# Attention denominators: how the odd pair's inverses are moved between partitions for each group of heads, and the semaphore that reports it

A Trainium2 kernel in raw Bass, reviewed for correctness before it was run.

## The reference

~~~python
import numpy as np
import jax
import jax.numpy as jnp
def _softmax(x, axis=-1):
    return jax.nn.softmax(x, axis=axis)
def _gelu(x):
    return jax.nn.gelu(x, approximate=True)
def _silu(x):
    return jax.nn.silu(x)
def _sigmoid(x):
    return jax.nn.sigmoid(x)
def _layernorm(x, axis=-1, eps=1e-05):
    m = jnp.mean(x, axis=axis, keepdims=True)
    v = jnp.var(x, axis=axis, keepdims=True)
    return (x - m) / jnp.sqrt(v + eps)
def _scatter_add(tgt, idx, src, axis=0):
    return tgt.at[idx].add(src)
def _segment_sum(src, seg, n):
    return jax.ops.segment_sum(src, seg, n)
kernel_name = 'mk_seq_postln_d1_jaxref_r4_ce4fcf'
def setup_inputs(seed: int=0):
    np.random.seed(seed)
    _w = jnp.asarray
    def _L0_attn_setup():
        import jax, jax.numpy as jnp
        import numpy as np
        B, N, D = (2, 512, 256)
        H, FD, HD = (16, 16, 64)
        ENC = 128
        EPS = 1e-12
        RD = 4.0
        RRD = 2.0
        R2 = float(np.sqrt(2.0))
        def taylor_exp(x):
            x2 = (x[..., :, None] * x[..., None, :]).reshape(*x.shape[:-1], FD * FD) / R2
            return jnp.concatenate([jnp.ones_like(x[..., :1]), x / RRD, x2 / RD], axis=-1)
        key = jax.random.key(seed)
        ks = jax.random.split(key, 7)
        s = 1.0 / np.sqrt(D)
        x = jax.random.normal(ks[0], (B, N, D), dtype=jnp.float32)
        Wq = jax.random.normal(ks[1], (H * FD, D), dtype=jnp.float32) * s
        Wk = jax.random.normal(ks[2], (H * FD, D), dtype=jnp.float32) * s
        Wv = jax.random.normal(ks[3], (H * HD, D), dtype=jnp.float32) * s
        Wk_enc = jax.random.normal(ks[4], (H * FD, D), dtype=jnp.float32) * s
        Wv_enc = jax.random.normal(ks[5], (H * HD, D), dtype=jnp.float32) * s
        Wout = jax.random.normal(ks[6], (D, H * HD), dtype=jnp.float32) * s
        return {'x': x, 'Wq': Wq, 'Wk': Wk, 'Wv': Wv, 'Wk_enc': Wk_enc, 'Wv_enc': Wv_enc, 'Wout': Wout}
    _L0_attn_in = _L0_attn_setup()
    def _L0_ffn_setup():
        import jax, jax.numpy as jnp
        import numpy as np
        E, H, I = (8, 256, 1024)
        B, S = (4, 512)
        key = jax.random.key(seed)
        k0, k1, k2, k3 = jax.random.split(key, 4)
        s = 0.02
        return {'hidden_states': jax.random.normal(k0, (B, S, H), dtype=jnp.float32), 'w1': jax.random.normal(k1, (E, H, I), dtype=jnp.float32) * s, 'b1': jnp.zeros((E, I), dtype=jnp.float32), 'w2': jax.random.normal(k2, (E, I, H), dtype=jnp.float32) * s, 'b2': jnp.zeros((E, H), dtype=jnp.float32), 'wr': jax.random.normal(k3, (H, E), dtype=jnp.float32) * s, 'br': jnp.zeros((E,), dtype=jnp.float32)}
    _L0_ffn_in = _L0_ffn_setup()
    _d = {'L0_attn_x': _L0_attn_in['x'], 'L0_attn_Wq': _L0_attn_in['Wq'], 'L0_attn_Wk': _L0_attn_in['Wk'], 'L0_attn_Wv': _L0_attn_in['Wv'], 'L0_attn_Wk_enc': _L0_attn_in['Wk_enc'], 'L0_attn_Wv_enc': _L0_attn_in['Wv_enc'], 'L0_attn_Wout': _L0_attn_in['Wout'], 'L0_ffn_w1': _L0_ffn_in['w1'], 'L0_ffn_b1': _L0_ffn_in['b1'], 'L0_ffn_w2': _L0_ffn_in['w2'], 'L0_ffn_b2': _L0_ffn_in['b2'], 'L0_ffn_wr': _L0_ffn_in['wr'], 'L0_ffn_br': _L0_ffn_in['br']}
    _x0 = _d['L0_attn_x']
    _d['L0_attn_x'] = jax.random.normal(jax.random.fold_in(jax.random.key(seed), 1), (8, 512, 256), dtype=_x0.dtype)
    del _x0
    return _d
def reference(L0_attn_x, L0_attn_Wq, L0_attn_Wk, L0_attn_Wv, L0_attn_Wk_enc, L0_attn_Wv_enc, L0_attn_Wout, L0_ffn_w1, L0_ffn_b1, L0_ffn_w2, L0_ffn_b2, L0_ffn_wr, L0_ffn_br):
    def _L0_attn_ref(x, Wq, Wk, Wv, Wk_enc, Wv_enc, Wout):
        import jax, jax.numpy as jnp
        import numpy as np
        B, N, D = (2, 512, 256)
        H, FD, HD = (16, 16, 64)
        ENC = 128
        EPS = 1e-12
        RD = 4.0
        RRD = 2.0
        R2 = float(np.sqrt(2.0))
        def taylor_exp(x):
            x2 = (x[..., :, None] * x[..., None, :]).reshape(*x.shape[:-1], FD * FD) / R2
            return jnp.concatenate([jnp.ones_like(x[..., :1]), x / RRD, x2 / RD], axis=-1)
        b, n, _ = x.shape
        q = (x @ Wq.T).reshape(b, n, H, FD).transpose(0, 2, 1, 3)
        k = (x @ Wk.T).reshape(b, n, H, FD).transpose(0, 2, 1, 3)
        v = (x @ Wv.T).reshape(b, n, H, HD).transpose(0, 2, 1, 3)
        x_enc = x[:, :ENC]
        k_enc = (x_enc @ Wk_enc.T).reshape(b, ENC, H, FD).transpose(0, 2, 1, 3)
        v_enc = (x_enc @ Wv_enc.T).reshape(b, ENC, H, HD).transpose(0, 2, 1, 3)
        k_enc_f = taylor_exp(k_enc)
        q_f = taylor_exp(q)
        k_f = taylor_exp(k)
        A_qk = jnp.einsum('bhnd,bhmd->bhnm', q_f, k_f)
        A_qk = jnp.tril(A_qk)
        y1 = jnp.einsum('bhnm,bhme->bhne', A_qk, v)
        A_qk2 = jnp.einsum('bhnd,bhmd->bhnm', q_f, k_enc_f)
        y2 = jnp.einsum('bhnm,bhme->bhne', A_qk2, v_enc)
        k_state = k_enc_f.sum(axis=2, keepdims=True) + jnp.cumsum(k_f, axis=2)
        z = 1.0 / ((q_f * k_state).sum(axis=-1) + EPS)
        out = (y1 + y2) * z[..., None]
        out = out.transpose(0, 2, 1, 3).reshape(b, n, H * HD)
        return out @ Wout.T
    def _L0_ffn_ref(hidden_states, w1, b1, w2, b2, wr, br):
        import jax, jax.numpy as jnp
        import numpy as np
        E, H, I = (8, 256, 1024)
        B, S = (4, 512)
        b, s, h = hidden_states.shape
        x = hidden_states.reshape(-1, h)
        logits = x @ wr + br
        probs = jax.nn.softmax(logits, axis=-1)
        top_p, top_i = jax.lax.top_k(probs, 2)
        gate = top_p[:, 0] / (top_p[:, 0] + top_p[:, 1])
        top1 = top_i[:, 0]
        out = jnp.zeros_like(x)
        n_experts = w1.shape[0]
        for e in range(n_experts):
            hmid = jax.nn.gelu(x @ w1[e] + b1[e], approximate=False)
            hout = hmid @ w2[e] + b2[e]
            mask = top1 == e
            out = out + jnp.where(mask[:, None], hout * gate[:, None], 0.0)
        return out.reshape(b, s, h)
    x = L0_attn_x
    x = _layernorm(x + _L0_attn_ref(x, L0_attn_Wq, L0_attn_Wk, L0_attn_Wv, L0_attn_Wk_enc, L0_attn_Wv_enc, L0_attn_Wout), axis=-1)
    x = _layernorm(x + _L0_ffn_ref(x, L0_ffn_w1, L0_ffn_b1, L0_ffn_w2, L0_ffn_b2, L0_ffn_wr, L0_ffn_br), axis=-1)
    return x
_drawn_inputs = setup_inputs
def setup_inputs(seed=0):
    import zlib
    import numpy as np
    out = dict(_drawn_inputs(seed))
    spreads = {'L0_ffn_b1': (0.0, 0.409), 'L0_ffn_b2': (0.0, 0.1), 'L0_ffn_br': (0.0, 0.1)}
    factors = {}
    for name, (base, spread) in spreads.items():
        noise = np.random.default_rng([zlib.crc32(name.encode()), seed]).standard_normal(out[name].shape)
        drawn = base * np.exp(spread * noise) if base else spread * noise
        out[name] = jnp.asarray(drawn.astype(out[name].dtype))
    for name, factor in factors.items():
        out[name] = (out[name] * factor).astype(out[name].dtype)
    return out
~~~

## The kernel before

This version passed the check below.

Parts that the change does not touch are left out, as marked.

~~~python
from contextlib import ExitStack
import numpy as np
import concourse.bass as bass
from concourse import mybir
F32 = mybir.dt.float32
F32R = mybir.dt.float32r
BF16 = mybir.dt.bfloat16
I32 = mybir.dt.int32
ALU = mybir.AluOpType
ACT = mybir.ActivationFunctionType
AX = mybir.AxisListType
P = 128
B, N, D = 8, 512, 256
H, FD, HD = 16, 16, 64
NT = N // P
KD = D // P
PAIRS = H // 2
PM = 4
NK = N + P
E, I = 8, 1024
TOK = B * N
TT = TOK // P
IC = I // P
SLOTS = TT + E - 1
CQ = float(1.0 / (4.0 * np.sqrt(2.0)))
HALF_ROOT = float(np.sqrt(0.5))
EPS_Z, EPS_LN = 1e-12, 1e-5
SKIP = 2 * TOK
BLOCKS = [(NT, 0, 0), (0, 0, 512), (1, 128, 1024), (3, 384, 1408), (2, 256, 1536)]
HALVES = [(0, 1024), (1024, 1792)]
XP = 8
ONES = 32
GROUPS = PAIRS // 2
ATT = 4
X_HEADS = (5, 6, 7, 7, 10, 11, 14, 15)
RING = 2
U_Q, U_K, U_KE, U_V, U_HEAD = 0, 1, 2, 3, 8
USES = U_HEAD + 2 * H
def attention_and_experts(nc, xT_in, x_in, wqk_in, wv_in, wo_in, w1_in, b1_in, w2_in, b2_in, wr_in, br_in, out):
    ybuf = nc.dram_tensor("attention_rows", [TOK + 1, D], F32).ap()
    with ExitStack() as ctx:
        def sem(name):
            return ctx.enter_context(nc.semaphore(name))
        logits = ctx.enter_context(nc.sbuf_tensor("logits", [P, TT, E], F32))
        ident = ctx.enter_context(nc.sbuf_tensor("ident", [P, P], F32))
        attention(nc, sem, xT_in, x_in, wqk_in, wv_in, wo_in, wr_in, br_in, ybuf, logits, ident)
        experts(nc, sem, w1_in, b1_in, w2_in, b2_in, ybuf, logits, ident, out)
def attention(nc, sem, xT_in, x_in, wqk_in, wv_in, wo_in, wr_in, br_in, ybuf, logits, ident):
    with ExitStack() as ctx:
        def sb(name, shape, dt=F32):
            return ctx.enter_context(nc.sbuf_tensor(name, shape, dt))
        def ps(name, shape):
            return ctx.enter_context(nc.psum_tensor(name, shape, F32))
        wqk_h, wqk_l = sb("wqk_h", [P, 3, KD, D], F32R), sb("wqk_l", [P, 3, KD, D], F32R)
        wv_h, wv_l = sb("wv_h", [P, 2, KD, I], F32R), sb("wv_l", [P, 2, KD, I], F32R)
        wo = sb("wo", [P, PAIRS, D])
        wr = sb("wr", [P, KD, E])
        br = sb("br", [P, E])
        xh, xl = sb("xh", [P, KD, N], F32R), sb("xl", [P, KD, N], F32R)
        qh, ql = sb("qh", [P, 2, N], F32R), sb("ql", [P, 2, N], F32R)
        kh, kl = sb("kh", [P, 2, NK], F32R), sb("kl", [P, 2, NK], F32R)
        qop = sb("qop", [P, RING, 2, N], F32R)
        kop = sb("kop", [P, RING, NK], F32R)
        raw = sb("raw", [P, 2, 1792])
        weights_h, weights_l = sb("weights_h", [P, 2, 1792], F32R), sb("weights_l", [P, 2, 1792], F32R)
        values_h = sb("values_h", [P, NT + 1, H, HD + ONES], F32R)
        values_l = sb("values_l", [P, NT + 1, H, HD], F32R)
        att = sb("att", [P, ATT, N])
        denoms = sb("denoms", [P, 2, N])
        inverse = sb("inverse", [P, N])
        y = sb("y", [P, NT, D])
        xT = y[:, :, :].rearrange("p t d -> p (t d)").rearrange("p (k n) -> p k n", k=KD)
        xrow = raw[:, 1, 0:1024].rearrange("p (t d) -> p t d", t=NT)
        yT = sb("yT", [P, NT * KD, P])
        stats = sb("stats", [P, NT, 6])
        mv = sb("mv", [P, NT, 2])
        eps, minus_half = sb("y_eps", [P, 1]), sb("y_minus_half", [P, 1])
        rstd = sb("rstd", [P, NT])
        zrow = denoms[0:1, 0, 0:D]
        slot = [ps("slot0", [P, 1024]), ps("slot1", [P, 1024])]
        osum = [ps("osum0", [P, N]), ps("osum1", [P, N])]
        ysum = ps("ysum", [P, NT * D])
        w_loaded = [sem("w_loaded0"), sem("w_loaded1")]
        small_loaded = sem("small_loaded")
        w_split = sem("w_split")
        consts = sem("consts")
        zeroed = sem("zeroed")
        masks = sem("masks")
        xT_loaded, xrow_loaded = sem("xT_loaded"), sem("xrow_loaded")
        x_split = sem("x_split")
        slot_full = sem("slot_full")
        slot_free = [sem("slot_free0"), sem("slot_free1")]
        qk_hi, qk_lo = sem("qk_hi"), sem("qk_lo")
        op_ready = [sem(f"op_ready{i}") for i in range(RING)]
        v_hi = sem("v_hi")
        squared, masked, parts = sem("squared"), sem("masked"), sem("parts")
        w_hi = [sem("w_hi0"), sem("w_hi1")]
        o_full, copied, divided, att_used = sem("o_full"), sem("copied"), sem("divided"), sem("att_used")
        inverted, spread = sem("inverted"), sem("spread")
        moved, moved_act = sem("moved"), sem("moved_act")
        y_step, rstd_step, y_ready = sem("y_step"), sem("rstd_step"), sem("y_ready")
        turned, yT_ready = sem("turned"), sem("yT_ready")
        logits_full, logits_read = sem("logits_full"), sem("logits_read")
        y_stored = sem("y_stored")
        pool_passed, dve_passed, sp_passed = sem("pool_passed"), sem("dve_passed"), sem("sp_passed")
        CHUNKS = [(0, 0), (0, 1), (0, 2), (1, 0), (1, 1), (1, 2), (1, 3)]
        STEPS = 1 + 2 * NT
        FREED = U_HEAD // 2
        def use(it, u):
            return it * USES + u
        def batches(eng, body):
            body(0, True, False)
            with eng.Fori(1, B - 1) as it:
                body(it, False, False)
            body(B - 1, False, True)
        block = ctx.enter_context(nc.Block())
        @block.sync
        def _(sp):
            sp.dma_start(xT[:, :, :], xT_in[0]).then_inc(xT_loaded, 16)
            for n, (kind, c) in enumerate(CHUNKS):
                if n >= 2:
                    sp.wait_ge(w_split, 2 * (n - 1))
                src = wqk_in[:, c, :] if kind == 0 else wv_in[:, c, :]
                sp.dma_start(raw[:, n % 2, 0:src.shape[1]], src).then_inc(w_loaded[n % 2], 16)
            sp.dma_start(wo[:, :, :], wo_in).then_inc(small_loaded, 16)
            sp.dma_start(wr[:, :, :], wr_in).then_inc(small_loaded, 16)
            sp.dma_start(br[:, :], br_in.partition_broadcast(P)).then_inc(small_loaded, 16)
            sp.wait_ge(zeroed, 2)
            sp.dma_start(ybuf[0:1, :], zrow).then_inc(small_loaded, 16)
            def body(it, first, last):
                sp.wait_ge(qk_hi, it * 3 + 3)
                sp.wait_ge(qk_lo, it * 3 + 3)
                for p in range(PAIRS):
                    m, r = p // PM, 32 * (p % PM)
                    if p >= RING:
                        sp.wait_ge(slot_full, use(it, U_HEAD + 4 * (p - RING) + 4))
                    elif not first:
                        sp.wait_ge(slot_full, use(it, U_HEAD + 4 * (p - RING + PAIRS) + 4) - USES)
                    for c in range(4):
                        sp.dma_start(kop[32 * c:32 * c + 32, p % RING, :].bitcast(F32),
                                     (kh, kl, kh, kl)[c][r:r + 32, m, :].bitcast(F32)).then_inc(op_ready[p % RING], 16)
                        for s in range(0, 32, FD):
                            sp.dma_start(qop[32 * c + s:32 * c + s + FD, p % RING, s // FD, :].bitcast(F32),
                                         (qh, ql, ql, qh)[c][r + s:r + s + FD, m, :].bitcast(F32))\
                                .then_inc(op_ready[p % RING], 16)
                    if p == 1 and not first:
                        store(it - 1)
                    if p == 2 and not last:
                        if not first:
                            sp.wait_ge(y_stored, it * 16)
                            sp.sem_inc(sp_passed, 1)
                            sp.wait_ge(turned, it)
                        sp.dma_start(xT[:, :, :], xT_in[it + 1]).then_inc(xT_loaded, 16)
                sp.wait_ge(parts, it * (2 * H) + 2 * H)
                sp.dma_start(xrow[:, :, :], x_in[it]).then_inc(xrow_loaded, 16)
            def store(it):
                sp.wait_ge(y_ready, it * NT + NT)
                sp.dma_start(ybuf[1:TOK + 1, :].rearrange("(b t p) d -> b p t d", p=P, t=NT)[it],
                             y[:, :, :]).then_inc(y_stored, 16)
            batches(sp, body)
            store(B - 1)
            sp.wait_ge(y_stored, 16 * B)
            sp.wait_ge(small_loaded, 64)
        @block.gpsimd
        def _(pool):
            pool.memset(zrow, 0.0).then_inc(zeroed, 1)
            pool.memset(qop[:, :, :, :].bitcast(F32), 0.0).then_inc(zeroed, 1)
            pool.memset(ident[:, :], 0.0).then_inc(masks, 1)
            pool.memset(values_h[:, :, :, HD:HD + ONES].bitcast(F32), 1.0).then_inc(consts, 1)
            pool.memset(eps[:, :], EPS_LN).then_inc(masks, 1)
            pool.memset(minus_half[:, :], -0.5).then_inc(masks, 1)
            pool.wait_ge(masks, 3)
            pool.affine_select(out=ident[:, :], in_=ident[:, :], compare_op=ALU.not_equal, fill=1.0, base=0,
                               pattern=[[-1, P]], channel_multiplier=1).then_inc(consts, 1)
            def split_x(b, n):
                if n == 0:
                    pool.wait_ge(xT_loaded, b * 16 + 16)
                    pool.sem_inc(pool_passed, 1)
                    if not (isinstance(b, int) and b == 0):
                        pool.wait_ge(slot_full, use(b, U_HEAD) - USES)
                        pool.sem_inc(pool_passed, 1)
                k, c = n * KD // XP, n % (XP // KD) * (KD * N // XP)
                cols = slice(c, c + KD * N // XP)
                pool.tensor_copy(xh[:, k, cols], xT[:, k, cols]).then_inc(x_split, 1)
                pool.wait_ge(x_split, b * (2 * XP) + (2 * n + 1))
                pool.tensor_tensor(xl[:, k, cols], xT[:, k, cols], xh[:, k, cols].bitcast(F32),
                                   ALU.subtract).then_inc(x_split, 1)
            for n in range(XP):
                split_x(0, n)
            def deviation(b):
                pool.wait_ge(y_step, b * STEPS + STEPS)
                pool.tensor_tensor(rstd[:, :], mv[:, :, 1], eps[:, :].to_broadcast([P, NT]),
                                   ALU.add).then_inc(rstd_step, 1)
                pool.wait_ge(rstd_step, b * 2 + 1)
                pool.tensor_tensor(rstd[:, :], rstd[:, :], minus_half[:, :].to_broadcast([P, NT]),
                                   ALU.pow).then_inc(rstd_step, 1)
            def body(it, first, last):
                def cut(k, a, blocks):
                    w = raw[:, k, a:a + blocks * P].rearrange("p (b c) -> p b c", b=blocks)
                    pool.affine_select(out=w, in_=w, compare_op=ALU.is_ge, fill=-0.5, base=0,
                                       pattern=[[0, blocks], [1, P]], channel_multiplier=-1).then_inc(masked, 1)
                def divide(p):
                    g = p // 2
                    if p % 2 == 0:
                        pool.wait_ge(spread, it * (3 * GROUPS) + (3 * g + 3))
                        by = inverse[:, :]
                    else:
                        by = denoms[:, g % 2, :]
                        if g == GROUPS - 1:
                            pool.wait_ge(moved_act, it * 2 + 2)
                        else:
                            pool.wait_ge(moved, it * (32 * (GROUPS - 1)) + (32 * g + 32))
                    pool.tensor_tensor(att[:, p % ATT, :], att[:, p % ATT, :], by, ALU.mult).then_inc(divided, 1)
                if not first:
                    deviation(it - 1)
                for h in range(H):
                    pool.wait_ge(squared, it * (2 * H) + (2 * h + 1))
                    pool.sem_inc(pool_passed, 1)
                    cut(h % 2, 512, 1)
                    if h in (8, 12):
                        divide((h - 8) // 2)
                    pool.wait_ge(squared, it * (2 * H) + (2 * h + 2))
                    pool.sem_inc(pool_passed, 1)
                    cut(h % 2, 1024, 1)
                    cut(h % 2, 1408, 2)
                    if h in (9, 13):
                        divide((h - 7) // 2)
                    for n in range(XP):
                        if X_HEADS[n] == h and not last:
                            split_x(it + 1, n)
                divide(PAIRS - 4)
                divide(PAIRS - 3)
                divide(PAIRS - 2)
                divide(PAIRS - 1)
            batches(pool, body)
            deviation(B - 1)
        @block.scalar
        def _(act):
            def body(it, first, last):
                def square(h, half):
                        a, b = HALVES[half]
                        u = U_HEAD + 2 * h + half
                        act.wait_ge(slot_full, use(it, u) + 1)
                        if h >= 2 or not first:
                            act.wait_ge(parts, it * (2 * H) + (2 * h - 3 + half))
                        act.activation(raw[:, h % 2, a:b], slot[half][:, 0:b - a], ACT.Square,
                                       bias=HALF_ROOT).then_inc(squared, 1)
                def high_weights(h):
                    a, b = HALVES[1]
                    act.wait_ge(masked, it * (3 * H) + (3 * h + 3))
                    if h >= 2 or not first:
                        act.wait_ge(o_full, it * H + (h - 1))
                    act.activation(weights_h[:, h % 2, a:b], raw[:, h % 2, a:b], ACT.Identity,
                                   bias=0.5).then_inc(w_hi[1], 1)
                def copy_sums(h):
                    p, g, r = h // 2, h // 4, HD * (h % 2)
                    act.wait_ge(o_full, it * H + (h + 1))
                    if p >= ATT or not first:
                        act.wait_ge(att_used, it * PAIRS + (p - ATT + 1))
                    act.activation(att[r:r + HD, p % ATT, :], osum[h % 2][0:HD, :], ACT.Copy).then_inc(copied, 1)
                    if g >= 2 or not first:
                        act.wait_ge(divided, it * PAIRS + (2 * g - 2))
                    r += ONES * (p % 2)
                    act.activation(denoms[r:r + ONES, g % 2, :], osum[h % 2][HD:HD + ONES, :],
                                   ACT.Identity, bias=EPS_Z).then_inc(copied, 1)
                act.wait_ge(slot_full, use(it, U_Q) + 1)
                act.activation(qh[:, :, :], slot[0][:, :].rearrange("p (m n) -> p m n", m=2), ACT.Copy,
                               scale=CQ).then_inc(qk_hi, 1)
                act.wait_ge(slot_full, use(it, U_K) + 1)
                act.activation(kh[:, :, 0:N], slot[1][:, :].rearrange("p (m n) -> p m n", m=2),
                               ACT.Copy).then_inc(qk_hi, 1)
                act.wait_ge(slot_full, use(it, U_KE) + 1)
                act.activation(kh[:, :, N:NK], slot[0][:, 0:2 * P].rearrange("p (m n) -> p m n", m=2),
                               ACT.Copy).then_inc(qk_hi, 1)
                for t in range(NT + 1):
                    if t == 1 and not first:
                        spread_inverses(it - 1, GROUPS - 1)
                    act.wait_ge(slot_full, use(it, U_V + t) + 1)
                    if t == 0 and not first:
                        act.wait_ge(o_full, it * H)
                    act.activation(values_h[:, t, :, 0:HD],
                                   slot[(U_V + t) % 2][:, :].rearrange("p (h d) -> p h d", h=H),
                                   ACT.Copy).then_inc(v_hi, 1)
                for h in range(H):
                    if h >= 3:
                        copy_sums(h - 3)
                    square(h, 0)
                    if h >= 1:
                        high_weights(h - 1)
                    square(h, 1)
                    if h in (7, 11, 15):
                        spread_inverses(it, (h - 7) // 4)
                copy_sums(H - 3)
                high_weights(H - 1)
                copy_sums(H - 2)
                copy_sums(H - 1)
            def spread_inverses(b, g):
                act.wait_ge(inverted, b * GROUPS + (g + 1))
                if g > 0 or not (isinstance(b, int) and b == 0):
                    act.wait_ge(divided, b * PAIRS + (2 * g - 1))
                src = denoms[:, g % 2, :]
                act.activation(inverse[:, :], src, ACT.Copy).then_inc(spread, 1)
                act.wait_ge(spread, b * (3 * GROUPS) + (3 * g + 1))
                for r in (0, HD):
                    act.activation(inverse[r + ONES:r + HD, :], src[r:r + ONES, :], ACT.Copy).then_inc(spread, 1)
                act.wait_ge(spread, b * (3 * GROUPS) + (3 * g + 3))
                for r in (0, HD):
                    if g == GROUPS - 1:
                        act.activation(src[r:r + ONES, :], src[r + ONES:r + HD, :], ACT.Copy).then_inc(moved_act, 1)
                    else:
                        act.dma_start(src[r:r + ONES, :], src[r + ONES:r + HD, :]).then_inc(moved, 16)
            batches(act, body)
            spread_inverses(B - 1, GROUPS - 1)
        @block.vector
        def _(dve):
            for n, (kind, c) in enumerate(CHUNKS):
                hi, lo = (wqk_h, wqk_l) if kind == 0 else (wv_h, wv_l)
                if kind == 0:
                    hi, lo = hi[:, c, :, :].rearrange("p k n -> p (k n)"), lo[:, c, :, :].rearrange("p k n -> p (k n)")
                else:
                    hi, lo = hi[:, c // 2, c % 2, :], lo[:, c // 2, c % 2, :]
                src = raw[:, n % 2, 0:hi.shape[1]]
                dve.wait_ge(w_loaded[n % 2], 16 * (n // 2 + 1))
                dve.tensor_copy(hi, src).then_inc(w_split, 1)
                dve.wait_ge(w_split, 2 * n + 1)
                dve.tensor_tensor(lo, src, hi.bitcast(F32), ALU.subtract).then_inc(w_split, 1)
            def body(it, first, last):
                def low(dst, src, factor, hi, n, free):
                    dve.wait_ge(qk_hi, it * 3 + n)
                    dve.scalar_tensor_tensor(dst, src, factor, hi.bitcast(F32), ALU.mult, ALU.subtract).then_inc(qk_lo, 1)
                    dve.wait_ge(qk_lo, it * 3 + n)
                    dve.sem_inc(slot_free[free], 1)
                def low_values(t):
                    dve.wait_ge(v_hi, it * (NT + 1) + (t + 1))
                    u = U_V + t
                    dve.tensor_tensor(values_l[:, t, :, :], slot[u % 2][:, :].rearrange("p (h d) -> p h d", h=H),
                                      values_h[:, t, :, 0:HD].bitcast(F32), ALU.subtract).then_inc(slot_free[u % 2], 1)
                def split_weights(h, k):
                        a, b = HALVES[k]
                        src = raw[:, h % 2, a:b]
                        if k == 0:
                            dve.wait_ge(masked, it * (3 * H) + (3 * h + 1))
                            if h >= 2 or not first:
                                dve.wait_ge(o_full, it * H + (h - 1))
                            dve.tensor_scalar(weights_h[:, h % 2, a:b], src, 0.5, None, ALU.add).then_inc(w_hi[0], 1)
                        dve.wait_ge(w_hi[k], it * H + (h + 1))
                        dve.scalar_tensor_tensor(weights_l[:, h % 2, a:b], src, 0.5,
                                                 weights_h[:, h % 2, a:b].bitcast(F32), ALU.add,
                                                 ALU.subtract).then_inc(parts, 1)
                m2 = "p (m n) -> p m n"
                low(ql[:, :, :], slot[0][:, :].rearrange(m2, m=2), CQ, qh[:, :, :], 1, 0)
                low(kl[:, :, 0:N], slot[1][:, :].rearrange(m2, m=2), 1.0, kh[:, :, 0:N], 2, 1)
                low(kl[:, :, N:NK], slot[0][:, 0:2 * P].rearrange(m2, m=2), 1.0, kh[:, :, N:NK], 3, 0)
                if not first:
                    invert(it - 1, GROUPS - 1)
                low_values(0)
                low_values(1)
                low_values(2)
                if not first:
                    residual(it - 1)
                    moments(it - 1)
                low_values(3)
                if not first:
                    normalise(it - 1)
                low_values(4)
                if not first:
                    turned_rows(it - 1)
                    logits_of(it - 1)
                for h in range(H):
                    split_weights(h, 0)
                    if h in (5, 9, 13):
                        invert(it, (h - 5) // 4)
                    split_weights(h, 1)
            def invert(b, g):
                dve.wait_ge(copied, b * (2 * H) + (8 * g + 8))
                dve.reciprocal(denoms[:, g % 2, :], denoms[:, g % 2, :]).then_inc(inverted, 1)
            def residual(b):
                dve.wait_ge(att_used, b * PAIRS + PAIRS)
                dve.wait_ge(xrow_loaded, b * 16 + 16)
                if not (isinstance(b, int) and b == 0):
                    dve.wait_ge(y_stored, b * 16)
                dve.tensor_tensor(y[:, :, :], ysum[:, :].rearrange("p (t d) -> p t d", t=NT), xrow[:, :, :],
                                  ALU.add).then_inc(y_step, 1)
            def moments(b):
                dve.wait_ge(y_step, b * STEPS + 1)
                for t in range(NT):
                    dve.bn_stats(stats[:, t, :], y[:, t, :]).then_inc(y_step, 1)
                dve.wait_ge(y_step, b * STEPS + (1 + NT))
                dve.sem_inc(dve_passed, 1)
                for t in range(NT):
                    dve.bn_aggr(mv[:, t, :], stats[:, t, :]).then_inc(y_step, 1)
            def normalise(b):
                dve.wait_ge(rstd_step, b * 2 + 2)
                for t in range(NT):
                    dve.tensor_scalar(y[:, t, :], y[:, t, :], mv[:, t, 0:1], rstd[:, t:t + 1], ALU.subtract,
                                      ALU.mult).then_inc(y_ready, 1)
            def turned_rows(b):
                dve.wait_ge(turned, b + 1)
                for k in range(2):
                    dve.tensor_copy(yT[:, 4 * k:4 * k + 4, :],
                                    osum[k][:, :].rearrange("p (t n) -> p t n", n=P)).then_inc(yT_ready, 1)
            def logits_of(b):
                dve.wait_ge(logits_full, b + 1)
                dve.tensor_tensor(logits[:, bass.ts(b, NT), :], osum[1][:, 0:NT * E].rearrange("p (t e) -> p t e", e=E),
                                  br[:, :].unsqueeze(1).to_broadcast([P, NT, E]), ALU.add).then_inc(logits_read, 1)
            batches(dve, body)
            invert(B - 1, GROUPS - 1)
            residual(B - 1)
            moments(B - 1)
            normalise(B - 1)
            turned_rows(B - 1)
            logits_of(B - 1)
        @block.tensor
        def _(pe):
            def three(dst, wh, wl, vh, vl):
                parts = [(wh, vh), (wh, vl), (wl, vh)]
                for n, (a, b) in enumerate((a, b) for a in range(3) for b in range(KD)):
                    last = pe.matmul(dst, parts[a][0](b), parts[a][1](b), start=(n == 0), stop=(n == 3 * KD - 1))
                return last
            def take(it, u):
                if u >= 2:
                    pe.wait_ge(slot_free[u % 2], it * FREED + u // 2)
                elif not (isinstance(it, int) and it == 0):
                    pe.wait_ge(squared, it * (2 * H))
            def turn_rows(b):
                pe.wait_ge(y_ready, b * NT + NT)
                pe.wait_ge(copied, b * (2 * H) + 2 * H)
                for t in range(NT):
                    for k in range(KD):
                        n = t * KD + k
                        last = pe.transpose(osum[n // 4][:, n % 4 * P:n % 4 * P + P], y[:, t, k * P:(k + 1) * P],
                                            ident[:, :])
                last.then_inc(turned, 1)
            def router(b):
                pe.wait_ge(yT_ready, b * 2 + 2)
                for t in range(NT):
                    for k in range(KD):
                        last = pe.matmul(osum[1][:, t * E:(t + 1) * E], yT[:, t * KD + k, :], wr[:, k, :],
                                         start=(k == 0), stop=(k == KD - 1))
                last.then_inc(logits_full, 1)
            def output(it, p):
                pe.wait_ge(divided, it * PAIRS + (p + 1))
                if p == 0 and not (isinstance(it, int) and it == 0):
                    pe.wait_ge(y_step, it * STEPS - (STEPS - 1))
                for t in range(NT):
                    last = pe.matmul(ysum[:, t * D:(t + 1) * D], att[:, p % ATT, t * P:(t + 1) * P], wo[:, p, :],
                                     start=(p == 0 and t % 2 == 0), stop=(p == PAIRS - 1), skip_group_check=True)
                    if t == NT - 1:
                        last.then_inc(att_used, 1)
            def body(it, first, last_batch):
                def project_qk(u, w, cols, sl):
                    take(it, u)
                    for m in range(2):
                        lo, hi = m * P, (m + 1) * P
                        last = three(slot[sl][:, m * cols:(m + 1) * cols],
                                     lambda k: wqk_h[:, w, k, lo:hi], lambda k: wqk_l[:, w, k, lo:hi],
                                     lambda k: xh[:, k, 0:cols], lambda k: xl[:, k, 0:cols])
                    last.then_inc(slot_full, 1)
                def project_values(t):
                    u, enc = U_V + t, int(t == NT)
                    a = 0 if enc else t * P
                    take(it, u)
                    for c in range(2):
                        last = three(slot[u % 2][:, c * 512:(c + 1) * 512],
                                     lambda k: xh[:, k, a:a + P], lambda k: xl[:, k, a:a + P],
                                     lambda k: wv_h[:, enc, k, c * 512:(c + 1) * 512],
                                     lambda k: wv_l[:, enc, k, c * 512:(c + 1) * 512])
                    last.then_inc(slot_full, 1)
                def scores(h, half):
                    p = h // 2
                    if h % 2 == 0 and half == 0:
                        pe.wait_ge(op_ready[p % RING], it * (192 * PAIRS // RING) + 192 * (p // RING + 1))
                    if h == 0:
                        pe.wait_ge(slot_free[half], it * FREED + FREED)
                    else:
                        pe.wait_ge(squared, it * (2 * H) + (2 * h + half - 1))
                    off = HALVES[half][0]
                    for j, q0, col in BLOCKS[2 * half:2 * half + 2 + half]:
                        k0 = j * P
                        last = pe.matmul(slot[half][:, col - off:col - off + N - q0], kop[:, p % RING, k0:k0 + P],
                                         qop[:, p % RING, h % 2, q0:N], start=True, stop=True)
                    last.then_inc(slot_full, 1)
                def weigh(h, half):
                    pe.wait_ge(parts, it * (2 * H) + (2 * h + half + 1))
                    if half == 0 and (h >= 2 or not first):
                        pe.wait_ge(copied, it * (2 * H) + (2 * h - 2))
                    if half == 0 and h == 1 and not first:
                        pe.wait_ge(logits_read, it)
                    for n, (j, q0, col) in enumerate(BLOCKS[2 * half:2 * half + 2 + half]):
                        vh = values_h[:, j, h, :]
                        wh, wl = weights_h[:, h % 2, col:col + N - q0], weights_l[:, h % 2, col:col + N - q0]
                        dst = osum[h % 2][0:HD + ONES, :]
                        pe.matmul(dst[:, q0:N], vh, wh, start=(half == 0 and n == 0), stop=False)
                        pe.matmul(dst[0:HD, q0:N], values_l[:, j, h, :], wh, start=False, stop=False)
                        last = pe.matmul(dst[:, q0:N], vh, wl, start=False, stop=(half == 1 and n == 2))
                    if half == 1:
                        last.then_inc(o_full, 1)
                if first:
                    pe.wait_ge(w_split, 6)
                pe.wait_ge(x_split, it * (2 * XP) + 2 * XP)
                project_qk(U_Q, 0, N, 0)
                project_qk(U_K, 1, N, 1)
                project_qk(U_KE, 2, P, 0)
                if first:
                    pe.wait_ge(w_split, 2 * len(CHUNKS))
                    pe.wait_ge(small_loaded, 64)
                    pe.wait_ge(consts, 2)
                for t in range(NT + 1):
                    project_values(t)
                    if t == 2 and not first:
                        last_output(it - 1)
                if not first:
                    turn_rows(it - 1)
                scores(0, 0)
                if not first:
# ... lines 516 to 534 left out
def experts(nc, sem, w1_in, b1_in, w2_in, b2_in, ybuf, logits, ident, out):
    with ExitStack() as ctx:
        def sb(name, shape, dt=F32):
            return ctx.enter_context(nc.sbuf_tensor(name, shape, dt))
        def ps(name, shape):
            return ctx.enter_context(nc.psum_tensor(name, shape, F32))
# ... lines 541 to 557 left out
LOADED_EARLY = 2
# ... lines 559 to 561 left out
def route(nc, ctx, sem, w_seq, table_loaded, w_sem, routed, w1, w2, b1, b2, w1_in, w2_in, b1_in, b2_in,
          logits, row_index, out_index, gates, expert_of):
    def sb(name, shape, dt=F32):
        return ctx.enter_context(nc.sbuf_tensor(name, shape, dt))
    def ps(name, shape):
        return ctx.enter_context(nc.psum_tensor(name, shape, F32))
# ... lines 568 to 722 left out
def run_experts(nc, ctx, sem, w_seq, w1, w2, b1, b2, row_index, out_index, gates, expert_of,
                ybuf, ident, out, w_sem, w1_in, w2_in):
    RING = 4
    UNROLL = 4
    PEELED = 3
    def sb(name, shape, dt=F32):
        return ctx.enter_context(nc.sbuf_tensor(name, shape, dt))
    def ps(name, shape):
        return ctx.enter_context(nc.psum_tensor(name, shape, F32))
# ... lines 732 to 758 left out
    NORM = 4
    FINAL = 4
# ... lines 761 to 773 left out
    def _(sp):
        for e in range(LOADED_EARLY, E):
            load_expert(sp, e, w1, w2, w1_in, w2_in, w_sem)
            sp.wait_ge(w_sem[(e - 1) % 2], 32 * ((e - 1) // 2 + 1))
            if e - 1 == LOADED_EARLY - 1:
                sp.sem_inc(w_seq, LOADED_EARLY)
            else:
                sp.sem_inc(w_seq, 1)
        sp.wait_ge(w_sem[(E - 1) % 2], 32 * ((E - 1) // 2 + 1))
# ... lines 783 to 827 left out
    def _(act):
        def turn(s, k):
# ... lines 830 to 832 left out
            act.activation(rowsT[:, k % 2, :, :], turned[:, :].rearrange("p (k n) -> p k n", k=KD),
                           ACT.Copy).then_inc(rowsT_ready, 1)
        def body(s, k):
            if not (isinstance(s, int) and s == SLOTS - 1):
# ... lines 837 to 918 left out
_OUT = (B, N, D)
def kernel(**inputs):
# ... lines 921 to 944 left out
    args = [nc.dram_tensor(k, v.shape, mybir.dt.from_np(v.dtype), kind="ExternalInput").ap() for k, v in arrays.items()]
    out = nc.dram_tensor("out", _OUT, F32, kind="ExternalOutput").ap()
# ... lines 947 to 950 left out
~~~

## The change

Each group of four heads inverts its softmax-style denominators together. The odd pair's inverses must then be copied from partitions 32..63 and 96..127 of `denoms` to the 32 partitions below them. Until now three groups per batch did this with small DMAs issued from the scalar queue, and only the last group used scalar-engine copies. The change uses scalar-engine copies for every group, avoiding the DMA's fixed completion latency, and merges the two semaphores into one `moved` counted by ones.

~~~diff
--- before.py
+++ after.py
@@ -96,9 +96,9 @@
         squared, masked, parts = sem("squared"), sem("masked"), sem("parts")
         w_hi = [sem("w_hi0"), sem("w_hi1")]
         o_full, copied, divided, att_used = sem("o_full"), sem("copied"), sem("divided"), sem("att_used")
         inverted, spread = sem("inverted"), sem("spread")
-        moved, moved_act = sem("moved"), sem("moved_act")
+        moved = sem("moved")
         y_step, rstd_step, y_ready = sem("y_step"), sem("rstd_step"), sem("y_ready")
         turned, yT_ready = sem("turned"), sem("yT_ready")
         logits_full, logits_read = sem("logits_full"), sem("logits_read")
         y_stored = sem("y_stored")
@@ -205,12 +205,9 @@
                         pool.wait_ge(spread, it * (3 * GROUPS) + (3 * g + 3))
                         by = inverse[:, :]
                     else:
                         by = denoms[:, g % 2, :]
-                        if g == GROUPS - 1:
-                            pool.wait_ge(moved_act, it * 2 + 2)
-                        else:
-                            pool.wait_ge(moved, it * (32 * (GROUPS - 1)) + (32 * g + 32))
+                        pool.wait_ge(moved, it * (2 * GROUPS) + (2 * g + 2))
                     pool.tensor_tensor(att[:, p % ATT, :], att[:, p % ATT, :], by, ALU.mult).then_inc(divided, 1)
                 if not first:
                     deviation(it - 1)
                 for h in range(H):
@@ -304,12 +301,9 @@
                 for r in (0, HD):
                     act.activation(inverse[r + ONES:r + HD, :], src[r:r + ONES, :], ACT.Copy).then_inc(spread, 1)
                 act.wait_ge(spread, b * (3 * GROUPS) + (3 * g + 3))
                 for r in (0, HD):
-                    if g == GROUPS - 1:
-                        act.activation(src[r:r + ONES, :], src[r + ONES:r + HD, :], ACT.Copy).then_inc(moved_act, 1)
-                    else:
-                        act.dma_start(src[r:r + ONES, :], src[r + ONES:r + HD, :]).then_inc(moved, 16)
+                    act.activation(src[r:r + ONES, :], src[r + ONES:r + HD, :], ACT.Copy).then_inc(moved, 1)
             batches(act, body)
             spread_inverses(B - 1, GROUPS - 1)
         @block.vector
         def _(dve):
~~~

## The check

The check is the build for the chip, then a run in the instruction-level simulator with its race detector on. The run must end, and the outputs must be finite and agree with the reference within bounds. The ways it can end:

A. it passes
B. a data race: two accesses to the same memory (SBUF, PSUM or DRAM) that nothing orders, a PSUM bank conflict among them
C. a semaphore race: a wait that different increments can meet, or an increment or clear that is not ordered with a wait and can change what the wait sees
D. deadlock or hang: instructions wait on each other for ever, whether the build finds the cycle, the simulator stops, or the run times out
E. NaN or inf turns up in an output or on the way
F. wrong values: finite, but they differ from the reference by more than the check allows
G. a read of memory that was never written or still holds another tile's data, or an access out of bounds
H. the build refuses the kernel: no space, an operand or instruction that the hardware rules do not allow, or a check of the builder such as low-precision accumulation
I. the chip stops the program with an error

## The review, before the run

The change touches one buffer, `denoms`, and one semaphore, `moved`. The risks are the new count, the order of accesses around the in-place copy, and whether extra work on the scalar queue closes a wait cycle.

**Counts.** `spread_inverses(b, g)` now adds 1 to `moved` twice per group. GROUPS is 4, so a batch adds 8, which matches `it * (2 * GROUPS) + (2 * g + 2)`.
- ACT reaches groups 0, 1 and 2 at h = 7, 11 and 15. Group 3 comes at t == 1 of the next body, or after the loop for the last batch.
- The order is therefore g = 0..3 of batch b, then batch b+1. The value after group g of batch b is exactly 8b + 2g + 2.
- All increments come from one in-order engine. No DMA increments this semaphore any more, so no 16-step increments are mixed in.
- In the code shown, the only waiter is `divide(p)` for odd p, and no use of `moved_act` remains. The left-out PE lines would be expected to wait on `divided`, as `output` does.

**The copy itself.** `src[r:r + ONES, :]` is written from `src[r + ONES:r + HD, :]` for r = 0 and 64.
- The written ranges 0..31 and 64..95 are disjoint from the read ranges 32..63 and 96..127.
- The earlier reads of the overwritten rows are the full copy into `inverse` and the two 32-row copies. All three have finished at `act.wait_ge(spread, b * (3 * GROUPS) + (3 * g + 3))`.
- The DVE reciprocal is ordered by the wait on `inverted`.
- One wait followed by two activations is the form group 3 already ran in the passing version. Slot 0 (g = 0, 2) differs from slot 1 only in its free offset.

**Reader.** The odd `divide` reads all 128 rows of `denoms[:, g % 2, :]`. Rows 0..31 and 64..95 are covered by `moved`. Rows 32..63 and 96..127 are the reciprocal's output, ordered through `inverted`, ACT and `moved`.

**Reuse of the slot.** `copy_sums` for group g waits for `divided` at `it * PAIRS + (2 * g - 2)`, so divides 0..2g-3 are done.
- Group g-2 owns pairs 2g-4 and 2g-3, so its odd reader has finished. That reader itself waited for both moves.
- The chain ACT move, `moved`, Pool divide, `divided`, ACT write therefore covers write after write and write after read.
- Across batches, g = 0 needs 8·it − 2, which includes the previous divide(5), the last reader of slot 0. For g = 1 it needs 8·it, which includes divide(7).

**Progress.** ACT gains no wait, because the DMAs already stood behind the same `spread` wait. Four edges were checked:
- divide(1), in Pool's h = 9, needs `moved` 2, given at ACT's h = 7.
- divide(3), in Pool's h = 13, needs 4, given at ACT's h = 11.
- `copy_sums(8)`, in ACT's h = 11, needs `divided` 2. Pool's h = 9 needs square(9, 1), which ACT has already issued.
- `copy_sums(12)`, in ACT's h = 15, needs `divided` 4. Pool's h = 13 needs square(13, 1), also earlier in ACT's stream.

The last group's late move after the next batch's first value copy is unchanged.

**Rules and numerics.** These are fp32 SBUF-to-SBUF Copy activations of 32 partitions starting at 0, 32, 64 and 96. They are legal already in group 3 and in `inverse[r + ONES:r + HD, :]`. A Copy with unit scale gives the same fp32 value as the DMA, so outputs and routing do not shift.

**Untouched and safe.** `zrow` overlays `denoms` slot 0, but its store is still awaited through `small_loaded` 64 before PE gives ACT any sums. No PSUM access changes. Every byte read was written by `copy_sums` and the reciprocal.

The place deserving the least trust is the merged count across the batch boundary, where group 3 of batch it−1 is issued inside body it. It works out: 8(it−1) + 8 is reached before any increment of batch it.

Chances: A 95%, B 1.5%, C 0.5%, D 1%, E 0.3%, F 0.7%, G 0.3%, H 0.5%, I 0.2%.

Forecast: A

## The result

The version passed the check.

## Which parts matter

Each of these was run through the same check:

- the change without its part at lines 100 to 100 (from `moved, moved_act = sem("moved"), sem("moved_act")`) of the kernel before: passed the check

## Why

The version passed. The change replaces three groups' DMAs with a form that group 3 already ran in the passing version before, and it renumbers one semaphore to match.

**Count on `moved`.** GROUPS is 4, and each call of `spread_inverses` adds 1 twice.
- One batch adds 8. The wait `pool.wait_ge(moved, it * (2 * GROUPS) + (2 * g + 2))` asks for 8·it + 2, 4, 6 and 8.
- ACT issues groups 0, 1 and 2 at h = 7, 11 and 15, and group 3 at t == 1 of the next body or after `batches(act, body)`. Group 3 of batch it−1 brings the count to 8·it before any group of batch it.
- The last wait of the run asks for 8·7 + 8 = 64, which is the total over 8 batches.
- Two slips would break it. Keeping the old multiples of 32 would make Pool wait for a value the copies never reach. Waiting for 2g + 1 would let the odd divide read rows 64..95 before the second copy has finished. Neither was run.

**Copy inside `denoms`.** `act.wait_ge(spread, b * (3 * GROUPS) + (3 * g + 3))` stands before both copies.
- All three reads that fill `inverse` have therefore finished before rows 0..31 and 64..95 are overwritten.
- The copies read rows 32..63 and 96..127, so source and destination do not overlap. The second copy touches nothing that the first does.
- The reciprocal is ordered before them by the wait on `inverted`.
- Without that wait, the overwrite would follow the two 32-row reads by queue order alone; the full copy is already covered by the earlier wait for 3g + 1 (not run).

**Reuse of a slot.** `act.wait_ge(divided, it * PAIRS + (2 * g - 2))` comes before new sums go into `denoms`.
- For g = 2 the wait asks for two divides of this batch. The second is pair 1, the odd reader of slot 0.
- For g = 0 of a later batch the value is 8·it − 2, which includes pair 5, the odd reader of group 2.
- Each odd reader waited for both copies first, so the chain copy, `moved`, divide, `divided`, new sums closes.

**Progress.** ACT receives no new wait, because the DMAs stood behind the same `spread` wait.
- In code order, group 0's copies end ACT's h = 7. Pool's divide(1) is at h = 9, and ACT's copy_sums(8) is at h = 11.
- Pool reaches divide(1) once `squared` counts square(9, 1), which ACT issues in h = 9, before copy_sums(8). No cycle forms on this path.

**What the runs decide.** The version as a whole passed, which covers the count, the race detector and the values. The run without the part at line 100 kept the `moved_act` declaration and also passed, so deleting that declaration is tidying and does not carry the result. No run isolates the new wait or the new copies, and no timing is shown, so the expected gain in speed is not settled.

## On a chip

The copies' order rests on explicit semaphore waits in the code, which do not depend on simulator timing, but no chip run is shown. Speed is open too: by the formula in the Trainium skill, "ScalarE: Activation LUTs", an activation with immediate scale and bias takes about 186 ns + 0.833·512 ≈ 613 ns, so each of the three groups adds roughly 1.2 µs of scalar-engine work, less any overlap, in place of DMAs with a fixed cost of about 2 µs each. Whether that helps depends on how busy the scalar engine is, which nothing here measures.

## The review in hindsight

The forecast of A was right. The deciding step was working out the merged count, "The value after group g of batch b is exactly 8b + 2g + 2", together with the batch boundary, where group 3 of one batch is issued inside the next body. The review also traced the slot's reuse through `divided` and compared the order of ACT's and Pool's steps at h = 7, 9, 11, 13 and 15, which addressed races and deadlock in turn.

One statement was firmer than its support: "A Copy with unit scale gives the same fp32 value as the DMA". The code before, with such copies in group 3 and into `inverse` for every group, shows that the outputs stayed within the bounds; bitwise equality with a DMA is not shown. The pass is consistent with the claim but does not prove it.

## What to carry to other kernels

When a DMA is replaced by an engine instruction, recompute every wait on its semaphore: a DMA adds 16 and a compute instruction here adds 1, so the per-trip multiplier and the offset both change. When two semaphores are merged, list the increments in issue order across the trip boundary and check that the last one of a trip lands before the first of the next, which issue order alone does not show when DMAs or several engines make the increments. Then follow the chain from the new writer to the reader and back to the next overwrite of the buffer, and check that the issuing engine, which now does the work itself, closes no wait cycle.
